# Overlapping the layer norm with the V projection in the attention prologue, with norm and weight-rounding work redistributed across engines

A Trainium2 kernel in raw Bass, reviewed for correctness before it was run.

## The reference

~~~python
import numpy as np
import jax
import jax.numpy as jnp
def _softmax(x, axis=-1):
    return jax.nn.softmax(x, axis=axis)
def _gelu(x):
    return jax.nn.gelu(x, approximate=True)
def _silu(x):
    return jax.nn.silu(x)
def _sigmoid(x):
    return jax.nn.sigmoid(x)
def _layernorm(x, axis=-1, eps=1e-05):
    m = jnp.mean(x, axis=axis, keepdims=True)
    v = jnp.var(x, axis=axis, keepdims=True)
    return (x - m) / jnp.sqrt(v + eps)
def _scatter_add(tgt, idx, src, axis=0):
    return tgt.at[idx].add(src)
def _segment_sum(src, seg, n):
    return jax.ops.segment_sum(src, seg, n)
kernel_name = 'mk_seq_preln_d2_jaxref_r8_7f4aa4'
def setup_inputs(seed: int=0):
    np.random.seed(seed)
    _w = jnp.asarray
    def _L0_attn_setup():
        import math
        import jax, jax.numpy as jnp
        import numpy as np
        HIDDEN = 128
        NUM_HEADS = 16
        NUM_QUERIES = 2
        NUM_Q_HEADS = NUM_HEADS * NUM_QUERIES
        HEAD_DIM = 64
        Q_DIM = NUM_Q_HEADS * HEAD_DIM
        KV_DIM = NUM_HEADS * HEAD_DIM
        BATCH, SEQ = (4, 128)
        def _alibi_slopes(num_heads: int) -> np.ndarray:
            closest_pow2 = 2 ** int(math.floor(math.log2(num_heads)))
            base = 2.0 ** (-2.0 ** (-(math.log2(closest_pow2) - 3)))
            powers = np.arange(1, closest_pow2 + 1, dtype=np.float32)
            slopes = base ** powers
            if closest_pow2 != num_heads:
                extra_base = 2.0 ** (-2.0 ** (-(math.log2(2 * closest_pow2) - 3)))
                extra_powers = np.arange(1, 2 * (num_heads - closest_pow2) + 1, 2, dtype=np.float32)
                slopes = np.concatenate([slopes, extra_base ** extra_powers])
            return slopes[:num_heads].astype(np.float32)
        ALIBI_SLOPES = jnp.asarray(_alibi_slopes(NUM_Q_HEADS))
        key = jax.random.key(seed)
        k1, k2, k3 = jax.random.split(key, 3)
        inputs = jax.random.normal(k1, (BATCH, SEQ, HIDDEN), dtype=jnp.float32)
        W_qkv = jax.random.normal(k2, (HIDDEN, Q_DIM + 2 * KV_DIM), dtype=jnp.float32) * (1.0 / math.sqrt(HIDDEN))
        W_out = jax.random.normal(k3, (Q_DIM, HIDDEN), dtype=jnp.float32) * (1.0 / math.sqrt(Q_DIM))
        return {'inputs': inputs, 'W_qkv': W_qkv, 'W_out': W_out}
    _L0_attn_in = _L0_attn_setup()
    def _L0_ffn_setup():
        import jax, jax.numpy as jnp
        import numpy as np
        DIM = 128
        HIDDEN = 384
        SCALE = 1.0 / 127.0
        def _dequant(w_int, dtype):
            return w_int.astype(dtype) * jnp.asarray(SCALE, dtype)
        key = jax.random.key(seed)
        k_x, k_g, k_u, k_d = jax.random.split(key, 4)
        x = jax.random.normal(k_x, (4, 256, DIM), dtype=jnp.float32)
        w_gate = jax.random.randint(k_g, (HIDDEN, DIM), -127, 128, dtype=jnp.int32)
        w_up = jax.random.randint(k_u, (HIDDEN, DIM), -127, 128, dtype=jnp.int32)
        w_down = jax.random.randint(k_d, (DIM, HIDDEN), -127, 128, dtype=jnp.int32)
        return {'x': x, 'w_gate': w_gate, 'w_up': w_up, 'w_down': w_down}
    _L0_ffn_in = _L0_ffn_setup()
    def _L1_attn_setup():
        import jax, jax.numpy as jnp
        import numpy as np
        DIM = 128
        HEADS = 16
        HEAD_DIM = 64
        key = jax.random.key(seed)
        ks = jax.random.split(key, 6)
        inner = HEADS * HEAD_DIM
        s = 0.02
        return {'x': jax.random.normal(ks[0], (2, 256, DIM), dtype=jnp.float32), 'Wq': jax.random.normal(ks[1], (DIM, inner), dtype=jnp.float32) * s, 'Wk': jax.random.normal(ks[2], (DIM, inner), dtype=jnp.float32) * s, 'Wv': jax.random.normal(ks[3], (DIM, inner), dtype=jnp.float32) * s, 'Wo': jax.random.normal(ks[4], (inner, DIM), dtype=jnp.float32) * s, 'bo': jax.random.normal(ks[5], (DIM,), dtype=jnp.float32) * s}
    _L1_attn_in = _L1_attn_setup()
    def _L1_ffn_setup():
        import jax, jax.numpy as jnp
        import numpy as np
        CAPACITY_FACTOR = 1.25
        key = jax.random.key(seed)
        ks = jax.random.split(key, 6)
        B, S, H, E = (4, 512, 128, 8)
        scale = 1.0 / np.sqrt(H)
        return {'tokens': jax.random.normal(ks[0], (B, S, H), dtype=jnp.float32), 'gate_w': jax.random.normal(ks[1], (E, H), dtype=jnp.float32) * scale, 'w1': jax.random.normal(ks[2], (E, H, H), dtype=jnp.float32) * scale, 'b1': jax.random.normal(ks[3], (E, H), dtype=jnp.float32) * 0.01, 'w2': jax.random.normal(ks[4], (E, H, H), dtype=jnp.float32) * scale, 'b2': jax.random.normal(ks[5], (E, H), dtype=jnp.float32) * 0.01}
    _L1_ffn_in = _L1_ffn_setup()
    _d = {'L0_attn_inputs': _L0_attn_in['inputs'], 'L0_attn_W_qkv': _L0_attn_in['W_qkv'], 'L0_attn_W_out': _L0_attn_in['W_out'], 'L0_ffn_w_gate': _L0_ffn_in['w_gate'], 'L0_ffn_w_up': _L0_ffn_in['w_up'], 'L0_ffn_w_down': _L0_ffn_in['w_down'], 'L1_attn_Wq': _L1_attn_in['Wq'], 'L1_attn_Wk': _L1_attn_in['Wk'], 'L1_attn_Wv': _L1_attn_in['Wv'], 'L1_attn_Wo': _L1_attn_in['Wo'], 'L1_attn_bo': _L1_attn_in['bo'], 'L1_ffn_gate_w': _L1_ffn_in['gate_w'], 'L1_ffn_w1': _L1_ffn_in['w1'], 'L1_ffn_b1': _L1_ffn_in['b1'], 'L1_ffn_w2': _L1_ffn_in['w2'], 'L1_ffn_b2': _L1_ffn_in['b2']}
    _x0 = _d['L0_attn_inputs']
    _d['L0_attn_inputs'] = jax.random.normal(jax.random.fold_in(jax.random.key(seed), 1), (2, 1024, 128), dtype=_x0.dtype)
    del _x0
    return _d
def reference(L0_attn_inputs, L0_attn_W_qkv, L0_attn_W_out, L0_ffn_w_gate, L0_ffn_w_up, L0_ffn_w_down, L1_attn_Wq, L1_attn_Wk, L1_attn_Wv, L1_attn_Wo, L1_attn_bo, L1_ffn_gate_w, L1_ffn_w1, L1_ffn_b1, L1_ffn_w2, L1_ffn_b2):
    def _L0_attn_ref(inputs, W_qkv, W_out):
        import math
        import jax, jax.numpy as jnp
        import numpy as np
        HIDDEN = 128
        NUM_HEADS = 16
        NUM_QUERIES = 2
        NUM_Q_HEADS = NUM_HEADS * NUM_QUERIES
        HEAD_DIM = 64
        Q_DIM = NUM_Q_HEADS * HEAD_DIM
        KV_DIM = NUM_HEADS * HEAD_DIM
        BATCH, SEQ = (4, 128)
        def _alibi_slopes(num_heads: int) -> np.ndarray:
            closest_pow2 = 2 ** int(math.floor(math.log2(num_heads)))
            base = 2.0 ** (-2.0 ** (-(math.log2(closest_pow2) - 3)))
            powers = np.arange(1, closest_pow2 + 1, dtype=np.float32)
            slopes = base ** powers
            if closest_pow2 != num_heads:
                extra_base = 2.0 ** (-2.0 ** (-(math.log2(2 * closest_pow2) - 3)))
                extra_powers = np.arange(1, 2 * (num_heads - closest_pow2) + 1, 2, dtype=np.float32)
                slopes = np.concatenate([slopes, extra_base ** extra_powers])
            return slopes[:num_heads].astype(np.float32)
        ALIBI_SLOPES = jnp.asarray(_alibi_slopes(NUM_Q_HEADS))
        B, S, _ = inputs.shape
        qkv = inputs @ W_qkv
        q = qkv[..., :Q_DIM].reshape(B, S, NUM_Q_HEADS, HEAD_DIM).transpose(0, 2, 1, 3)
        k = qkv[..., Q_DIM:Q_DIM + KV_DIM].reshape(B, S, NUM_HEADS, HEAD_DIM).transpose(0, 2, 1, 3)
        v = qkv[..., Q_DIM + KV_DIM:].reshape(B, S, NUM_HEADS, HEAD_DIM).transpose(0, 2, 1, 3)
        k = jnp.repeat(k, NUM_QUERIES, axis=1)
        v = jnp.repeat(v, NUM_QUERIES, axis=1)
        pos = jnp.arange(S)
        rel = (pos[None, :] - pos[:, None]).astype(jnp.float32)
        bias = ALIBI_SLOPES[:, None, None] * rel[None, :, :]
        scores = jnp.einsum('bhqd,bhkd->bhqk', q, k) / math.sqrt(HEAD_DIM)
        scores = scores + bias[None]
        causal = pos[:, None] >= pos[None, :]
        scores = jnp.where(causal[None, None], scores, -jnp.inf)
        attn = jax.nn.softmax(scores, axis=-1)
        out = jnp.einsum('bhqk,bhkd->bhqd', attn, v)
        out = out.transpose(0, 2, 1, 3).reshape(B, S, Q_DIM)
        return out @ W_out
    def _L0_ffn_ref(x, w_gate, w_up, w_down):
        import jax, jax.numpy as jnp
        import numpy as np
        DIM = 128
        HIDDEN = 384
        SCALE = 1.0 / 127.0
        def _dequant(w_int, dtype):
            return w_int.astype(dtype) * jnp.asarray(SCALE, dtype)
        wg = _dequant(w_gate, x.dtype)
        wu = _dequant(w_up, x.dtype)
        wd = _dequant(w_down, x.dtype)
        gate = jnp.einsum('bsd,hd->bsh', x, wg)
        up = jnp.einsum('bsd,hd->bsh', x, wu)
        h = jax.nn.silu(gate) * up
        return jnp.einsum('bsh,dh->bsd', h, wd)
    def _L1_attn_ref(x, Wq, Wk, Wv, Wo, bo):
        import jax, jax.numpy as jnp
        import numpy as np
        DIM = 128
        HEADS = 16
        HEAD_DIM = 64
        N, S, _ = x.shape
        scale = 1.0 / np.sqrt(HEAD_DIM).astype(np.float32)
        q = (x @ Wq).reshape(N, S, HEADS, HEAD_DIM).transpose(0, 2, 1, 3)
        k = (x @ Wk).reshape(N, S, HEADS, HEAD_DIM).transpose(0, 2, 1, 3)
        v = (x @ Wv).reshape(N, S, HEADS, HEAD_DIM).transpose(0, 2, 1, 3)
        logits = jnp.einsum('nhid,nhjd->nhij', q, k) * scale
        causal = 1000000000.0 * (jnp.tril(jnp.ones((S, S), dtype=logits.dtype)) - 1.0)
        logits = logits + causal[None, None, :, :]
        attn = jax.nn.softmax(logits, axis=-1)
        out = jnp.einsum('nhij,nhjd->nhid', attn, v)
        out = out.transpose(0, 2, 1, 3).reshape(N, S, HEADS * HEAD_DIM)
        return out @ Wo + bo
    def _L1_ffn_ref(tokens, gate_w, w1, b1, w2, b2):
        import jax, jax.numpy as jnp
        import numpy as np
        CAPACITY_FACTOR = 1.25
        B, S, H = tokens.shape
        E = gate_w.shape[0]
        N = B * S
        cap = int(CAPACITY_FACTOR * N / E)
        x = tokens.reshape(N, H)
        probs = jax.nn.softmax(x @ gate_w.T, axis=-1)
        top2_w, top2_idx = jax.lax.top_k(probs, 2)
        a_e = top2_idx.reshape(-1)
        a_w = top2_w.reshape(-1)
        tok_id = jnp.arange(2 * N) // 2
        counts = jnp.bincount(a_e, length=E)
        keep = counts <= cap
        valid = keep[a_e]
        onehot = jax.nn.one_hot(a_e, E, dtype=jnp.int32)
        pos = jnp.take_along_axis(jnp.cumsum(onehot, axis=0) - 1, a_e[:, None], axis=1)[:, 0]
        p = jnp.where(valid, jnp.minimum(pos, cap - 1), cap)
        x_a = x[tok_id]
        buf = jnp.zeros((E, cap + 1, H), dtype=x.dtype).at[a_e, p].set(x_a)
        h = jax.nn.silu(jnp.einsum('ech,efh->ecf', buf, w1) + b1[:, None, :])
        y = jnp.einsum('ecf,egf->ecg', h, w2) + b2[:, None, :]
        contrib = y[a_e, p] * (a_w * valid.astype(x.dtype))[:, None]
        out = contrib.reshape(N, 2, H).sum(axis=1)
        return out.reshape(B, S, H)
    x = L0_attn_inputs
    x = x + _L0_attn_ref(_layernorm(x, axis=-1), L0_attn_W_qkv, L0_attn_W_out)
    x = x + _L0_ffn_ref(_layernorm(x, axis=-1), L0_ffn_w_gate, L0_ffn_w_up, L0_ffn_w_down)
    x = x + _L1_attn_ref(_layernorm(x, axis=-1), L1_attn_Wq, L1_attn_Wk, L1_attn_Wv, L1_attn_Wo, L1_attn_bo)
    x = x + _L1_ffn_ref(_layernorm(x, axis=-1), L1_ffn_gate_w, L1_ffn_w1, L1_ffn_b1, L1_ffn_w2, L1_ffn_b2)
    return x
_drawn_inputs = setup_inputs
def setup_inputs(seed=0):
    import zlib
    import numpy as np
    out = dict(_drawn_inputs(seed))
    spreads = {}
    factors = {'L1_attn_Wq': 32.754,
     'L1_attn_Wk': 32.809,
     'L1_attn_Wv': 32.09,
     'L1_attn_Wo': 31.902,
     'L1_attn_bo': 64.0}
    for name, (base, spread) in spreads.items():
        noise = np.random.default_rng([zlib.crc32(name.encode()), seed]).standard_normal(out[name].shape)
        drawn = base * np.exp(spread * noise) if base else spread * noise
        out[name] = jnp.asarray(drawn.astype(out[name].dtype))
    for name, factor in factors.items():
        out[name] = (out[name] * factor).astype(out[name].dtype)
    return out
~~~

## The kernel before

This version passed the check below.

Parts that the change does not touch are left out, as marked.

~~~python
import numpy as np
import concourse.bass as bass
from concourse import mybir
from contextlib import ExitStack
F32 = mybir.dt.float32
F32R = mybir.dt.float32r
I32 = mybir.dt.int32
ALU = mybir.AluOpType
ACT = mybir.ActivationFunctionType
AX = mybir.AxisListType
P = 128
C = 128
BATCH = 2
SEQ = 1024
TOK = BATCH * SEQ
NT = TOK // P
QT = SEQ // P
D = 64
KVH = 16
FH = 384
E = 8
SCORE_BANKS = [[0], [1], [0], [2], [0, 1], [1, 2], [0, 1], [1, 2]]
LAG = 3
CAP = int(1.25 * TOK / E)
EPS = 1e-5
MASKED = -1e34
LANES = 4
# ... lines 28 to 30 left out
class Core:
    def __init__(self, nc, ctx):
        self.nc = nc
        def sb(name, shape, dt=F32):
            return ctx.enter_context(nc.sbuf_tensor(name, shape, dt))
        def ps(name, cols):
            return ctx.enter_context(nc.psum_tensor(name, [P, cols], F32))
# ... lines 38 to 41 left out
        self.S = [self.scores[:, 0:1024], self.scores[:, 1024:2048]]
        self.TP = [ps("TP0", 512), ps("TP1", 512), self.scores[:, 1536:2048]]
        self.O = ps("O", 512)
        self.PJ = ps("PJ", 512)
def wait_apart(eng, sem, value, passed):
    wait(eng, sem, value)
    if not isinstance(value, int):
        eng.sem_inc(passed, 1)
def wait(eng, sem, value):
    if isinstance(value, int) and value <= 0:
        return
    eng.wait_ge(sem, value)
class Norm:
    def __init__(self, core, ctx, name, exact):
        nc = core.nc
        self.core, self.exact = core, exact
        def sb(n, shape, dt=F32):
            return ctx.enter_context(nc.sbuf_tensor(f"{name}_{n}", shape, dt))
        def sem(n):
            return ctx.enter_context(nc.semaphore(f"{name}_{n}"))
        self.xn = sb("xn", [P, NT, C])
        self.sum = sb("sum", [P, NT])
        self.neg_mean = sb("neg_mean", [P, NT])
        self.squares = sb("squares", [P, NT])
        self.var = sb("var", [P, NT])
        self.std = sb("std", [P, NT])
        self.rstd = sb("rstd", [P, NT])
        self.tmp = sb("tmp", [P, NT])
        if exact:
            self.xT = sb("xT", [P, TOK])
        self.summed = sem("summed")
# ... lines 73 to 78 left out
        self.turned = sem("turned")
        self.rounded = sem("rounded")
        self.split = sem("split")
    STEPS = NT // LANES
    def vector(self, dve, hi=None, lo=None):
        nc, x = self.core.nc, self.core.x
        n = [0]
        def then(ins):
            n[0] += 1
            ins.then_inc(self.dve_done, 1)
            dve.wait_ge(self.dve_done, n[0])
        for g in range(self.STEPS + 1):
            if g < self.STEPS:
                s = slice(g * LANES, (g + 1) * LANES)
                nc.vector.reduce_sum(self.sum[:, s], x[:, s, :], axis=AX.X).then_inc(self.summed, 1)
            if g >= 1:
                s = slice((g - 1) * LANES, g * LANES)
                dve.wait_ge(self.summed, g)
                nc.vector.tensor_scalar(self.neg_mean[:, s], self.sum[:, s], -1.0 / C, None, ALU.mult)\
                    .then_inc(self.mean_ready, 1)
        for half in range(2):
            s = slice(half * NT // 2, (half + 1) * NT // 2)
            dve.wait_ge(self.squared, (half + 1) * self.STEPS // 2)
            nc.vector.tensor_scalar(self.var[:, s], self.squares[:, s], 1.0 / C, EPS, ALU.mult, ALU.add)\
                .then_inc(self.var_ready, 1)
            dve.wait_ge(self.std_ready, half + 1)
            then(nc.vector.reciprocal(self.rstd[:, s], self.std[:, s]))
            then(nc.vector.tensor_tensor(self.tmp[:, s], self.rstd[:, s], self.rstd[:, s], ALU.mult))
            then(nc.vector.tensor_tensor(self.tmp[:, s], self.tmp[:, s], self.var[:, s], ALU.mult))
            then(nc.vector.tensor_scalar(self.tmp[:, s], self.tmp[:, s], -0.5, 1.5, ALU.mult, ALU.add))
            then(nc.vector.tensor_tensor(self.rstd[:, s], self.rstd[:, s], self.tmp[:, s], ALU.mult))
            for t in range(s.start, s.stop):
                tile = nc.vector.tensor_scalar(self.xn[:, t, :], x[:, t, :], self.neg_mean[:, t:t + 1],
                                               self.rstd[:, t:t + 1], ALU.add, ALU.mult)
                if t % LANES == LANES - 1:
                    tile.then_inc(self.xn_ready, 1)
        if not self.exact:
            for g in range(self.STEPS):
                cols = slice(g * 512, (g + 1) * 512)
                dve.wait_ge(self.rounded, g + 1)
                nc.vector.tensor_tensor(lo[:, cols], self.core.TP[g % 2][:], hi[:, cols].bitcast(F32),
                                        ALU.subtract).then_inc(self.split, 1)
    def scalar(self, act, hi=None):
        nc = self.core.nc
        def sqrt(half):
            s = slice(half * NT // 2, (half + 1) * NT // 2)
            act.wait_ge(self.var_ready, half + 1)
            nc.scalar.activation(self.std[:, s], self.var[:, s], ACT.Sqrt).then_inc(self.std_ready, 1)
        for g in range(self.STEPS):
            act.wait_ge(self.mean_ready, g + 1)
            for t in range(g * LANES, (g + 1) * LANES):
                tile = nc.scalar.activation(self.xn[:, t, :], self.core.x[:, t, :], ACT.Square,
                                            bias=self.neg_mean[:, t:t + 1], accum_out=self.squares[:, t:t + 1])
            tile.then_inc(self.squared, 1)
            if g == self.STEPS // 2:
                sqrt(0)
        sqrt(1)
        for g in range(self.STEPS):
            act.wait_ge(self.turned, g + 1)
            out = self.xT if self.exact else hi
            nc.scalar.activation(out[:, g * 512:(g + 1) * 512], self.core.TP[g % 2][:], ACT.Copy)\
                .then_inc(self.rounded, 1)
    def tensor(self, pe):
        nc = self.core.nc
        for g in range(self.STEPS):
            pe.wait_ge(self.xn_ready, g + 1)
            if g >= 2:
                pe.wait_ge(self.rounded if self.exact else self.split, g - 1)
            for n in range(LANES):
                last = nc.tensor.transpose(self.core.TP[g % 2][:, n * P:(n + 1) * P],
                                           self.xn[:, g * LANES + n, :], self.core.ident[:])
            last.then_inc(self.turned, 1)
class Attention:
    def __init__(self, core, ctx, name, nq, w_q, w_k, w_out, slopes):
        nc = core.nc
        self.core, self.nq, self.name = core, nq, name
        self.w_q, self.w_k, self.w_out = w_q, w_k, w_out
        self.alibi = slopes is not None
        self.n = 2 * nq * QT
        self.groups = self.n // 4
        self.chunks = 12 * self.n // QT
        self.parts = 1 + nq
        self.proj = 2 * self.parts
        self.when = {2: [2, 4, 6, 10, 12, 15], 1: [1, 3, 5, 6]}[nq]
        self.weights_step = self.when[-1]
        def sb(n, shape, dt=F32):
            return ctx.enter_context(nc.sbuf_tensor(f"{name}_{n}", shape, dt))
        def sem(n):
            return ctx.enter_context(nc.semaphore(f"{name}_{n}"))
        self.xh = sb("xh", [P, TOK], F32R)
        self.xl = sb("xl", [P, TOK], F32R)
        self.V = sb("V", [P, NT, KVH * D])
        if self.alibi:
            self.rel = sb("rel", [P, SEQ])
            self.slopes = sb("slopes", [P, nq * KVH])
            self.slope = sb("slope", [P, nq])
        self.bias = [sb(f"bias{h}", [P, SEQ]) for h in range(nq if self.alibi else 1)]
        self.raw_qk = sb("raw_qk", [P, self.parts, D])
        self.raw_out = sb("raw_out", [P, nq, C])
# ... lines 178 to 190 left out
        self.pj_done = sem("pj_done")
        self.pj_hi = sem("pj_hi")
        self.pj_lo = sem("pj_lo")
        self.scored = sem("scored")
# ... lines 195 to 204 left out
    def loop_memory(self, ctx):
        nc, name, nq = self.core.nc, self.name, self.nq
        def sb(n, shape, dt=F32):
            return ctx.enter_context(nc.sbuf_tensor(f"{name}_{n}", shape, dt))
# ... lines 209 to 237 left out
    def projections(self, s, last):
# ... lines 239 to 242 left out
        return 1 - phase, self.when.index(k)
    def steps(self, first, last):
        for s in range(self.n + (LAG + 4 if last else 0)):
            def live(k):
# ... lines 247 to 267 left out
    def sync(self, sp):
        with sp.Fori(1, KVH) as j:
            self.load(sp, j)
    def pool_w_lo(self, pool, j, before):
        nc = self.core.nc
        wait(pool, *before)
        wait(pool, self.w_hi, j + 1)
        wait(pool, self.qk_loaded, (j + 1) * 32)
        for twice in range(2):
            last = nc.gpsimd.tensor_tensor(self.w_proj[:, :, 1, twice, :], self.raw_qk[:],
                                           self.w_proj[:, :, 0, twice, :].bitcast(F32), ALU.subtract)
        last.then_inc(self.w_lo, 1)
        return self.w_lo, j + 1
    def pool_bias(self, pool, j, h, freed, count, before):
        nc = self.core.nc
        wait(pool, *before)
        wait_apart(pool, self.maxed, freed, self.pool_passed)
        nc.gpsimd.tensor_copy(self.slope[:, h:h + 1], self.slopes[:, bass.ds(j * self.nq + h, 1)])\
            .then_inc(self.slope_ready, 1)
        wait_apart(pool, self.slope_ready, count, self.pool_passed)
        nc.gpsimd.tensor_tensor(self.bias[h][:], self.rel[:],
                                self.slope[:, h:h + 1].broadcast_to([P, SEQ]), ALU.mult)\
            .then_inc(self.bias_ready, 1)
        return self.bias_ready, count
    def gpsimd(self, pool):
        nc, n, nq = self.core.nc, self.n, self.nq
        PJ = 2 * self.proj
        def v_lo(j, b, count, before):
            wait(pool, *before)
            wait(pool, self.v_hi, count)
            nc.gpsimd.tensor_tensor(self.VS[b][:, :, 1, :], self.V[:, b * QT:(b + 1) * QT, bass.ds(j * D, D)],
                                    self.VS[b][:, :, 0, :].bitcast(F32), ALU.subtract).then_inc(self.v_lo, 1)
            return self.v_lo, count
        def w_o(j, freed, before):
            wait(pool, *before)
            wait(pool, self.out_loaded, (j + 1) * 32)
            wait_apart(pool, self.out_done, freed, self.pool_passed)
            nc.gpsimd.tensor_copy(self.w_o[:], self.raw_out[:]).then_inc(self.w_o_ready, 1)
            return self.w_o_ready, j + 1
        def project_lo(b, m, event, before):
            part, cols = self.part_of(b, m)
            wait(pool, *before)
            wait(pool, self.pj_hi, event + 1)
            if part == 0:
                hi, lo, rows = self.KH[b][:, cols], self.KL[b][:, cols], slice(0, P)
# ... lines 313 to 317 left out
            return self.pj_lo, event + 1
        def turn(i, last, before):
            for s in range(n):
                if pj := self.projections(s, last):
# ... lines 322 to 355 left out
    def scalar(self, act):
        nc, n, nq = self.core.nc, self.n, self.nq
        G, CH, PJ = self.groups, self.chunks, 2 * self.proj
        def v_hi(j, b, freed):
            wait(act, self.valued, freed)
            nc.scalar.activation(self.VS[b][:, :, 0, :], self.V[:, b * QT:(b + 1) * QT, bass.ds(j * D, D)],
                                 ACT.Copy).then_inc(self.v_hi, 1)
        def project_hi(b, m, event, freed, bank=self.core.PJ):
            part, cols = self.part_of(b, m)
# ... lines 365 to 369 left out
            rows = slice(0, P) if part == 0 else slice(D, P)
            nc.scalar.activation(self.pj_copy[m % 2][rows, :], bank[rows, :], ACT.Copy).then_inc(self.pj_hi, 1)
        def round_probs(i, e, c):
            b, h, t = self.place(e)
# ... lines 374 to 379 left out
            nc.scalar.activation(self.PH[g][:, k0:k0 + nk, (t % 4) * P:(t % 4 + 1) * P],
                                 self.core.TP[c % 3][:, 0:nk * P].rearrange("p (k q) -> p k q", q=P),
                                 ACT.Copy).then_inc(self.p_hi, 1)
        def turn(i, first, last):
            for s, live in self.steps(first, last):
                if live(s - LAG):
# ... lines 386 to 395 left out
                if e % 4 == 3 and live(e):
                    q = e // 4
                    wait(act, self.valued, self.at(i, G, q + 1))
                    wait(act, self.out_done, self.at(i, G, q - 1))
                    nc.scalar.activation(self.o_sb[q % 2][:], self.core.O[:], ACT.Copy).then_inc(self.o_copied, 1)
                if pj := self.projections(s, last):
                    phase = s // (n // 2)
# ... lines 403 to 420 left out
    def vector(self, dve):
        nc, n, nq = self.core.nc, self.n, self.nq
        G, CH, PJ = self.groups, self.chunks, 2 * self.proj
        def rest_of_probs(i, e, c):
# ... lines 425 to 430 left out
            nc.vector.tensor_tensor(self.PL[g][:, k0:k0 + nk, cols],
                                    self.core.TP[c % 3][:, 0:nk * P].rearrange("p (k q) -> p k q", q=P),
                                    self.PH[g][:, k0:k0 + nk, cols].bitcast(F32), ALU.subtract).then_inc(self.p_lo, 1)
        def turn(i, first, last):
            for s, live in self.steps(first, last):
                if s < n:
# ... lines 437 to 471 left out
    def tensor(self, pe):
        nc, n, nq = self.core.nc, self.n, self.nq
        G, CH, PJ = self.groups, self.chunks, 2 * self.proj
        def project(b, m, freed, weights, bank=self.core.PJ):
            part, cols = self.part_of(b, m)
            tok = slice(b * SEQ + cols.start, b * SEQ + cols.stop)
            if m == 0:
                wait(pe, self.w_lo, weights)
            wait(pe, self.pj_hi, freed)
            w = [self.w_proj[:, part, k, :, :].rearrange("c a d -> c (a d)") for k in range(2)]
            nc.tensor.matmul(bank[:], w[0], self.xh[:, tok], start=True, stop=False)
            nc.tensor.matmul(bank[:], w[1], self.xh[:, tok], start=False, stop=False)
            nc.tensor.matmul(bank[:], w[0], self.xl[:, tok], start=False, stop=True)\
                .then_inc(self.pj_done, 1)
        def turn_probs(i, e, c):
# ... lines 487 to 490 left out
            for k in range(k0, min(k0 + 4, t + 1)):
                mm = nc.tensor.transpose(self.core.TP[c % 3][:, (k - k0) * P:(k - k0 + 1) * P],
                                         self.prob[e % 4][:, k * P:(k + 1) * P], self.core.ident[:])
            mm.then_inc(self.turned, 1)
        def scores(i, s):
            b, h, t = self.place(s)
            if t == 0:
                wait(pe, self.pj_lo, self.at(i, PJ, self.proj * (1 + b) - 2 * (nq - 1 - h)))
            q = self.Q[b][h][:, t * P:(t + 1) * P]
            for j in sorted(range(len(self.score_banks(s))),
# ... lines 501 to 507 left out
        def values(i, e, first_tile, end_tile):
# ... lines 509 to 515 left out
            for k in range(first_tile, end_tile):
                lo = max(0, k - 4 * g) * P
                v = self.VS[b][:, k, :, :].rearrange("k a d -> k (a d)")
                nc.tensor.matmul(self.core.O[:, lo:512], v, self.PH[g][:, k, lo:512],
                                 start=(k == 0), stop=False)
                mm = nc.tensor.matmul(self.core.O[:, lo:512], v, self.PL[g][:, k, lo:512],
                                      start=False, stop=(k == t))
            if end_tile == t + 1:
                mm.then_inc(self.valued, 1)
        def project_out(i, e):
            b, h, t = self.place(e)
            q = e // 4
            wait(pe, self.o_copied, self.at(i, G, q + 1))
            if e == 3:
                wait(pe, self.w_o_ready, self.at(i, 1, 1))
            for k in range(4):
                mm = nc.tensor.matmul(self.core.O[:, k * C:(k + 1) * C],
                                      self.o_sb[q % 2][:, k * P:(k + 1) * P], self.w_o[:, h, :],
                                      start=True, stop=True)
            mm.then_inc(self.out_done, 1)
        def turn(i, first, last):
            for s, live in self.steps(first, last):
                if live(s - LAG):
                    turn_probs(i, s - LAG, self.first_chunk(s - LAG))
                if s < n:
                    scores(i, s)
                e = s - LAG - 4
                if e % 4 == 3 and live(e):
                    project_out(i, e)
                e = s - LAG - 3
                if e % QT == QT - 1 and live(e):
                    values(i, e, QT // 2, QT)
                if pj := self.projections(s, last):
                    phase = s // (n // 2)
                    project(*pj, self.at(i, PJ, self.proj * (1 + phase) + pj[1]), self.at(i, 1, 1 + phase))
                e = s - LAG - 2
                if e % 4 == 3 and live(e):
                    values(i, e, 0, QT // 2)
                if live(s - LAG):
                    for c in range(self.first_chunk(s - LAG) + 1, self.end_chunk(s - LAG)):
                        turn_probs(i, s - LAG, c)
        for m in range(self.proj):
            project(0, m, m - 2, 1, self.first_bank(m))
        wait(pe, self.pj_hi, self.proj)
        turn(0, True, False)
        with pe.Fori(1, KVH - 1) as i:
            turn(i, False, False)
        turn(KVH - 1, False, True)
def attention_layer(core, name, nq, w_q, w_k, w_v, w_out, slopes, x_in=None, bo=None):
    nc = core.nc
    with ExitStack() as ctx:
        att = Attention(core, ctx, name, nq, w_q, w_k, w_out, slopes)
        with ExitStack() as c1:
            norm = Norm(core, c1, name + "_norm", exact=False)
            wv = c1.enter_context(nc.sbuf_tensor(f"{name}_wv", [P, KVH * D], F32))
            wvh = c1.enter_context(nc.sbuf_tensor(f"{name}_wvh", [P, KVH * D], F32R))
            wvl = c1.enter_context(nc.sbuf_tensor(f"{name}_wvl", [P, KVH * D], F32R))
            bo_row = c1.enter_context(nc.sbuf_tensor(f"{name}_bo", [1, C], F32))
            def sem(n):
                return c1.enter_context(nc.semaphore(f"{name}_{n}"))
            x_loaded, wv_loaded, bo_loaded = sem("x_loaded"), sem("wv_loaded"), sem("bo_loaded")
            wv_hi, wv_lo, const_ready, const_step = sem("wv_hi"), sem("wv_lo"), sem("const_ready"), sem("const_step")
            v_done, v_act, v_dve = sem("v_done"), sem("v_act"), sem("v_dve")
            bo_wide = sem("bo_wide")
            block = c1.enter_context(nc.Block())
            @block.sync
            def _(sp):
                if x_in is not None:
                    for g in range(4):
                        sp.dma_start(core.x[:, 4 * g:4 * g + 4, :],
                                     x_in[4 * g * P:4 * (g + 1) * P, :].rearrange("(n p) c -> p n c", p=P))\
                            .then_inc(x_loaded, 16)
                sp.dma_start(wv[:], w_v).then_inc(wv_loaded, 16)
                att.load(sp, 0)
                if bo is not None:
                    sp.dma_start(bo_row[:], bo.rearrange("(a c) -> a c", a=1)).then_inc(bo_loaded, 16)
            @block.gpsimd
            def _(pool):
                if x_in is not None:
                    nc.gpsimd.memset(core.ident[:], 0.0).then_inc(const_step, 1)
                    nc.gpsimd.memset(core.ones_row[:], 1.0).then_inc(const_step, 1)
                    pool.wait_ge(const_step, 2)
                    nc.gpsimd.affine_select(out=core.ident[:], in_=core.ident[:], compare_op=ALU.not_equal,
                                            fill=1.0, base=0, pattern=[[-1, P]], channel_multiplier=1)\
                        .then_inc(const_ready, 1)
                table = att.rel if att.alibi else att.bias[0]
                if att.alibi:
                    for h in range(att.nq * KVH):
                        nc.gpsimd.memset(att.slopes[:, h:h + 1], float(slopes[h]))
                    nc.gpsimd.iota(table[:], pattern=[[8, SEQ]], base=-8 * (SEQ - P), channel_multiplier=-8,
                                   allow_small_or_imprecise_dtypes=True).then_inc(const_step, 1)
                else:
                    nc.gpsimd.memset(table[:], 0.0).then_inc(const_step, 1)
                pool.wait_ge(const_step, 3 if x_in is not None else 1)
                nc.gpsimd.affine_select(out=table[:], in_=table[:], compare_op=ALU.is_ge, fill=MASKED,
                                        base=SEQ - P, pattern=[[-1, SEQ]], channel_multiplier=1)\
                    .then_inc(const_step, 1)
                before = (const_step, 4 if x_in is not None else 2)
                if att.alibi:
                    before = att.pool_bias(pool, 0, 0, 0, 1, before)
                att.pool_w_lo(pool, 0, before)
            @block.vector
            def _(dve):
                if x_in is not None:
                    dve.wait_ge(x_loaded, 64)
                norm.vector(dve, att.xh, att.xl)
                dve.wait_ge(wv_hi, 1)
                nc.vector.tensor_tensor(wvl[:], wv[:], wvh[:].bitcast(F32), ALU.subtract).then_inc(wv_lo, 1)
                for t in range(NT):
                    dve.wait_ge(v_done, t + 1)
                    nc.vector.tensor_copy(att.V[:, t, 512:1024], core.S[t % 2][:, 512:1024]).then_inc(v_dve, 1)
                if bo is not None:
                    dve.wait_ge(bo_wide, 1)
                    nc.vector.tensor_tensor(core.x[:], core.x[:],
                                            core.PJ[:, 0:C].unsqueeze(1).broadcast_to([P, NT, C]), ALU.add)
            @block.scalar
            def _(act):
                norm.scalar(act, att.xh)
                act.wait_ge(wv_loaded, 16)
                nc.scalar.activation(wvh[:], wv[:], ACT.Copy).then_inc(wv_hi, 1)
                att.act_w_hi(act, 0, 0)
                for t in range(NT):
                    act.wait_ge(v_done, t + 1)
                    nc.scalar.activation(att.V[:, t, 0:512], core.S[t % 2][:, 0:512], ACT.Copy).then_inc(v_act, 1)
            @block.tensor
            def _(pe):
                if x_in is not None:
                    pe.wait_ge(const_ready, 1)
                norm.tensor(pe)
                if bo is not None:
                    pe.wait_ge(bo_loaded, 16)
                    nc.tensor.matmul(core.PJ[:, 0:C], core.ones_row[:], bo_row[:], start=True, stop=True)\
                        .then_inc(bo_wide, 1)
                pe.wait_ge(norm.split, norm.STEPS)
                pe.wait_ge(wv_lo, 1)
                for t in range(NT):
                    if t >= 2:
                        pe.wait_ge(v_act, t - 1)
                        pe.wait_ge(v_dve, t - 1)
                    xh, xl = att.xh[:, t * P:(t + 1) * P], att.xl[:, t * P:(t + 1) * P]
                    for half in range(2):
                        cols = slice(512 * half, 512 * half + 512)
                        out = core.S[t % 2][:, cols]
                        nc.tensor.matmul(out, xh, wvh[:, cols], start=True, stop=False)
                        nc.tensor.matmul(out, xh, wvl[:, cols], start=False, stop=False)
                        mm = nc.tensor.matmul(out, xl, wvh[:, cols], start=False, stop=True)
                    mm.then_inc(v_done, 1)
        with ExitStack() as c2:
            att.loop_memory(c2)
            block = c2.enter_context(nc.Block())
            @block.sync
            def _(sp):
                att.sync(sp)
            @block.gpsimd
            def _(pool):
                att.gpsimd(pool)
            @block.scalar
            def _(act):
                att.scalar(act)
            @block.vector
            def _(dve):
                att.vector(dve)
            @block.tensor
            def _(pe):
                att.tensor(pe)
def feed_forward(core, w_gate, w_up, w_down):
    nc = core.nc
    NF = FH // P
    SCALE = float(np.float32(1.0 / 127.0))
    with ExitStack() as ctx:
        norm = Norm(core, ctx, "ffn_norm", exact=True)
        def sb(n, shape, dt=F32):
            return ctx.enter_context(nc.sbuf_tensor(f"ffn_{n}", shape, dt))
        def sem(n):
            return ctx.enter_context(nc.semaphore(f"ffn_{n}"))
# ... lines 691 to 700 left out
        def _(sp):
            for k, w in enumerate((w_gate, w_up)):
                sp.dma_start(w_int[k][:], w.rearrange("(n f) c -> f n c", f=P)).then_inc(loaded, 16)
            sp.dma_start(w_int[2][:], w_down.rearrange("c (n f) -> c n f", f=P)).then_inc(loaded, 16)
        @block.gpsimd
        def _(pool):
            pool.wait_ge(loaded, 48)
            for k in range(3):
                nc.gpsimd.tensor_scalar(w_f[k][:], w_int[k][:], SCALE, None, ALU.mult).then_inc(dequant, 1)
        @block.tensor
        def _(pe):
            for k in range(3):
# ... lines 713 to 716 left out
                mm.then_inc(turned, 1)
            norm.tensor(pe)
            pe.wait_ge(copied, 3)
            def down(c):
# ... lines 721 to 728 left out
            for c in range(4):
                pe.wait_ge(norm.rounded, c + 1)
                for f in range(NF):
                    u = c * NF + f
                    x = norm.xT[:, c * 512:(c + 1) * 512]
                    if u >= 2:
                        pe.wait_ge(silued, u - 1)
                        pe.wait_ge(hidden, u - 1)
                    nc.tensor.matmul(core.S[u % 2][:, 0:512], w_T[0][:, f, :], x, start=True, stop=True)\
                        .then_inc(gated, 1)
                    nc.tensor.matmul(core.S[u % 2][:, 512:1024], w_T[1][:, f, :], x, start=True, stop=True)\
                        .then_inc(upped, 1)
                if c >= 1:
                    down(c - 1)
            down(3)
        @block.scalar
        def _(act):
            for k in range(3):
                act.wait_ge(turned, k + 1)
                o = 512 * (k // 2)
                nc.scalar.activation(w_T[k][:], core.S[k % 2][:, o:o + FH].rearrange("p (n c) -> p n c", c=P),
                                     ACT.Copy).then_inc(copied, 1)
            norm.scalar(act)
            for u in range(4 * NF):
                act.wait_ge(gated, u + 1)
                if u >= 2:
                    act.wait_ge(hidden, u - 1)
                nc.scalar.activation(silu[u % 2][:], core.S[u % 2][:, 0:512], ACT.Silu).then_inc(silued, 1)
        @block.vector
        def _(dve):
            norm.vector(dve)
            def add(c):
                dve.wait_ge(downed, c + 1)
                x = core.x[:, 4 * c:4 * c + 4, :]
                nc.vector.tensor_tensor(x, core.O[:].rearrange("p (n c) -> p n c", c=C), x, ALU.add)\
                    .then_inc(added, 1)
            for c in range(4):
                for f in range(NF):
# ... lines 767 to 776 left out
def mixture(core, gate_w, w1, b1, w2, b2):
    nc = core.nc
    with ExitStack() as ctx:
        norm = Norm(core, ctx, "moe_norm", exact=True)
        def sb(n, shape, dt=F32):
            return ctx.enter_context(nc.sbuf_tensor(f"moe_{n}", shape, dt))
        factor = sb("factor", [P, NT, E])
        any_kept = sb("any_kept", [1, 1], I32)
        with ExitStack() as c1:
            def sb1(n, shape, dt=F32):
                return c1.enter_context(nc.sbuf_tensor(f"gate_{n}", shape, dt))
            def sem(n):
                return c1.enter_context(nc.semaphore(f"gate_{n}"))
            gw, gwT = sb1("gw", [E, C]), sb1("gwT", [C, E])
            ones = sb1("ones", [P, P])
            order = sb1("order", [P, E])
            probs, left, score = (sb1(n, [P, NT, E]) for n in ("probs", "left", "score"))
            first, second = sb1("first", [P, NT, E]), sb1("second", [P, NT, E])
            most, total = sb1("most", [P, NT]), sb1("total", [P, NT])
            count, keep = sb1("count", [P, E]), sb1("keep", [P, E])
            loaded, consts, gw_turned, gw_copied = sem("loaded"), sem("consts"), sem("gw_turned"), sem("gw_copied")
# ... lines 798 to 801 left out
            def _(sp):
                sp.dma_start(gw[:], gate_w).then_inc(loaded, 16)
            @block.gpsimd
            def _(pool):
                nc.gpsimd.memset(ones[:], 1.0).then_inc(consts, 1)
                nc.gpsimd.iota(order[:], pattern=[[-1, E]], base=E, channel_multiplier=0,
                               allow_small_or_imprecise_dtypes=True).then_inc(consts, 1)
            @block.tensor
            def _(pe):
                pe.wait_ge(loaded, 16)
                nc.tensor.transpose(core.PJ[:, 0:E], gw[:], core.ident[0:E, 0:E]).then_inc(gw_turned, 1)
                norm.tensor(pe)
                pe.wait_ge(gw_copied, 1)
                pe.wait_ge(norm.rounded, norm.STEPS)
                for t in range(NT):
                    mm = nc.tensor.matmul(core.PJ[:, t * E:(t + 1) * E], norm.xT[:, t * P:(t + 1) * P], gwT[:],
                                          start=True, stop=True)
                mm.then_inc(logits_done, 1)
                pe.wait_ge(consts, 2)
                pe.wait_ge(counted, 1)
                nc.tensor.matmul(core.O[:, 0:E], ones[:], count[:], start=True, stop=True).then_inc(summed, 1)
            @block.scalar
            def _(act):
                act.wait_ge(gw_turned, 1)
                nc.scalar.activation(gwT[:], core.PJ[:, 0:E], ACT.Copy).then_inc(gw_copied, 1)
                norm.scalar(act)
                act.wait_ge(shifted, 1)
                nc.scalar.activation(probs[:], left[:], ACT.Exp).then_inc(exped, 1)
            @block.vector
            def _(dve):
                norm.vector(dve)
                n = [0]
                def then(ins):
                    n[0] += 1
                    ins.then_inc(dve_done, 1)
                    dve.wait_ge(dve_done, n[0])
                def by_row(ap):
                    return ap.unsqueeze(2).broadcast_to([P, NT, E])
                def by_expert(ap):
                    return ap.unsqueeze(1).broadcast_to([P, NT, E])
                logits = core.PJ[:, 0:NT * E].rearrange("p (n e) -> p n e", e=E)
                dve.wait_ge(logits_done, 1)
                then(nc.vector.reduce_max(most[:], logits, AX.X))
                nc.vector.tensor_tensor(left[:], logits, by_row(most[:]), ALU.subtract).then_inc(shifted, 1)
                dve.wait_ge(exped, 1)
                then(nc.vector.reduce_sum(total[:], probs[:], AX.X))
# ... lines 848 to 850 left out
                def top(p, out):
# ... lines 852 to 855 left out
                    then(nc.vector.tensor_tensor(out[:], score[:], by_row(most[:]), ALU.is_equal))
                top(probs, first)
                then(nc.vector.scalar_tensor_tensor(out=left[:], in0=first[:], scalar=-2.0, in1=probs[:],
                                                    op0=ALU.mult, op1=ALU.add))
                top(left, second)
                then(nc.vector.tensor_tensor(first[:], first[:], second[:], ALU.add))
                nc.vector.reduce_sum(count[:], first[:].rearrange("p n e -> p e n"), AX.X).then_inc(counted, 1)
                then(nc.vector.tensor_tensor(probs[:], probs[:], first[:], ALU.mult))
                dve.wait_ge(summed, 1)
                then(nc.vector.tensor_scalar(keep[:], core.O[:, 0:E], float(CAP), None, ALU.is_le))
                then(nc.vector.tensor_tensor(factor[:], probs[:], by_expert(keep[:]), ALU.mult))
                then(nc.vector.reduce_max(any_kept[:], keep[0:1, :], AX.X))
        experts(core, norm.xT, factor, any_kept, w1, b1, w2, b2)
def experts(core, xT, factor, any_kept, w1, b1, w2, b2):
    nc = core.nc
    CH = 4
    with ExitStack() as ctx:
        def sb(n, shape, dt=F32):
            return ctx.enter_context(nc.sbuf_tensor(f"exp_{n}", shape, dt))
        def sem(n):
            return ctx.enter_context(nc.semaphore(f"exp_{n}"))
# ... lines 877 to 961 left out
def store(core, out):
    nc = core.nc
    with nc.semaphore("stored") as stored, nc.Block() as block:
# ... lines 965 to 982 left out
_INS = ['L0_attn_inputs', 'L0_attn_W_qkv', 'L0_attn_W_out', 'L0_ffn_w_gate', 'L0_ffn_w_up', 'L0_ffn_w_down',
        'L1_attn_Wq', 'L1_attn_Wk', 'L1_attn_Wv', 'L1_attn_Wo', 'L1_attn_bo',
        'L1_ffn_gate_w', 'L1_ffn_w1', 'L1_ffn_b1', 'L1_ffn_w2', 'L1_ffn_b2']
def kernel(**inputs):
# ... lines 987 to 991 left out
    for name in _INS:
        a = np.ascontiguousarray(inputs[name])
        arrays[name] = a
        aps[name] = nc.dram_tensor(name, a.shape, mybir.dt.from_np(a.dtype), kind="ExternalInput").ap()
    out = nc.dram_tensor("out", (BATCH, SEQ, C), F32, kind="ExternalOutput").ap()
# ... lines 997 to 1000 left out
~~~

## The change

The change shortens the serial prologue of each attention layer. `Norm.vector` issues the second half's variance early and splits the low parts half by half. The tensor engine transposes only the first two groups before it starts the V projection, and fits the other two groups in between V tiles. The split of `wv` into high and low parts moves to GpSimd, and `Norm.scalar` is divided into a statistics part and a `round` part so that the feed-forward and mixture blocks can start their statistics before their weight copies. The wait on the first projections' high parts moves to just before the second score step.

~~~diff
--- before.py
+++ after.py
@@ -95,31 +95,40 @@
                 s = slice((g - 1) * LANES, g * LANES)
                 dve.wait_ge(self.summed, g)
                 nc.vector.tensor_scalar(self.neg_mean[:, s], self.sum[:, s], -1.0 / C, None, ALU.mult)\
                     .then_inc(self.mean_ready, 1)
-        for half in range(2):
+        def var(half):
             s = slice(half * NT // 2, (half + 1) * NT // 2)
             dve.wait_ge(self.squared, (half + 1) * self.STEPS // 2)
             nc.vector.tensor_scalar(self.var[:, s], self.squares[:, s], 1.0 / C, EPS, ALU.mult, ALU.add)\
                 .then_inc(self.var_ready, 1)
+        def scale(half):
+            s = slice(half * NT // 2, (half + 1) * NT // 2)
             dve.wait_ge(self.std_ready, half + 1)
             then(nc.vector.reciprocal(self.rstd[:, s], self.std[:, s]))
             then(nc.vector.tensor_tensor(self.tmp[:, s], self.rstd[:, s], self.rstd[:, s], ALU.mult))
             then(nc.vector.tensor_tensor(self.tmp[:, s], self.tmp[:, s], self.var[:, s], ALU.mult))
             then(nc.vector.tensor_scalar(self.tmp[:, s], self.tmp[:, s], -0.5, 1.5, ALU.mult, ALU.add))
             then(nc.vector.tensor_tensor(self.rstd[:, s], self.rstd[:, s], self.tmp[:, s], ALU.mult))
+            if half == 0:
+                var(1)
             for t in range(s.start, s.stop):
                 tile = nc.vector.tensor_scalar(self.xn[:, t, :], x[:, t, :], self.neg_mean[:, t:t + 1],
                                                self.rstd[:, t:t + 1], ALU.add, ALU.mult)
                 if t % LANES == LANES - 1:
                     tile.then_inc(self.xn_ready, 1)
-        if not self.exact:
-            for g in range(self.STEPS):
-                cols = slice(g * 512, (g + 1) * 512)
-                dve.wait_ge(self.rounded, g + 1)
-                nc.vector.tensor_tensor(lo[:, cols], self.core.TP[g % 2][:], hi[:, cols].bitcast(F32),
-                                        ALU.subtract).then_inc(self.split, 1)
-    def scalar(self, act, hi=None):
+        def rest(g):
+            cols = slice(g * 512, (g + 1) * 512)
+            dve.wait_ge(self.rounded, g + 1)
+            nc.vector.tensor_tensor(lo[:, cols], self.core.TP[g % 2][:], hi[:, cols].bitcast(F32),
+                                    ALU.subtract).then_inc(self.split, 1)
+        var(0)
+        for half in range(2):
+            scale(half)
+            if not self.exact:
+                rest(2 * half)
+                rest(2 * half + 1)
+    def scalar(self, act):
         nc = self.core.nc
         def sqrt(half):
             s = slice(half * NT // 2, (half + 1) * NT // 2)
             act.wait_ge(self.var_ready, half + 1)
@@ -132,16 +141,18 @@
             tile.then_inc(self.squared, 1)
             if g == self.STEPS // 2:
                 sqrt(0)
         sqrt(1)
+    def round(self, act, hi=None):
+        nc = self.core.nc
         for g in range(self.STEPS):
             act.wait_ge(self.turned, g + 1)
             out = self.xT if self.exact else hi
             nc.scalar.activation(out[:, g * 512:(g + 1) * 512], self.core.TP[g % 2][:], ACT.Copy)\
                 .then_inc(self.rounded, 1)
-    def tensor(self, pe):
+    def tensor(self, pe, steps=range(NT // LANES)):
         nc = self.core.nc
-        for g in range(self.STEPS):
+        for g in steps:
             pe.wait_ge(self.xn_ready, g + 1)
             if g >= 2:
                 pe.wait_ge(self.rounded if self.exact else self.split, g - 1)
             for n in range(LANES):
@@ -536,8 +547,10 @@
         def turn(i, first, last):
             for s, live in self.steps(first, last):
                 if live(s - LAG):
                     turn_probs(i, s - LAG, self.first_chunk(s - LAG))
+                if first and s == 1:
+                    wait(pe, self.pj_hi, self.proj)
                 if s < n:
                     scores(i, s)
                 e = s - LAG - 4
                 if e % 4 == 3 and live(e):
@@ -555,9 +568,8 @@
                     for c in range(self.first_chunk(s - LAG) + 1, self.end_chunk(s - LAG)):
                         turn_probs(i, s - LAG, c)
         for m in range(self.proj):
             project(0, m, m - 2, 1, self.first_bank(m))
-        wait(pe, self.pj_hi, self.proj)
         turn(0, True, False)
         with pe.Fori(1, KVH - 1) as i:
             turn(i, False, False)
         turn(KVH - 1, False, True)
@@ -609,19 +621,21 @@
                 pool.wait_ge(const_step, 3 if x_in is not None else 1)
                 nc.gpsimd.affine_select(out=table[:], in_=table[:], compare_op=ALU.is_ge, fill=MASKED,
                                         base=SEQ - P, pattern=[[-1, SEQ]], channel_multiplier=1)\
                     .then_inc(const_step, 1)
-                before = (const_step, 4 if x_in is not None else 2)
+                pool.wait_ge(wv_loaded, 16)
+                nc.gpsimd.tensor_copy(wvh[:], wv[:]).then_inc(wv_hi, 1)
+                pool.wait_ge(wv_hi, 1)
+                nc.gpsimd.tensor_tensor(wvl[:], wv[:], wvh[:].bitcast(F32), ALU.subtract).then_inc(wv_lo, 1)
+                before = (wv_lo, 1)
                 if att.alibi:
                     before = att.pool_bias(pool, 0, 0, 0, 1, before)
                 att.pool_w_lo(pool, 0, before)
             @block.vector
             def _(dve):
                 if x_in is not None:
                     dve.wait_ge(x_loaded, 64)
                 norm.vector(dve, att.xh, att.xl)
-                dve.wait_ge(wv_hi, 1)
-                nc.vector.tensor_tensor(wvl[:], wv[:], wvh[:].bitcast(F32), ALU.subtract).then_inc(wv_lo, 1)
                 for t in range(NT):
                     dve.wait_ge(v_done, t + 1)
                     nc.vector.tensor_copy(att.V[:, t, 512:1024], core.S[t % 2][:, 512:1024]).then_inc(v_dve, 1)
                 if bo is not None:
@@ -629,27 +643,30 @@
                     nc.vector.tensor_tensor(core.x[:], core.x[:],
                                             core.PJ[:, 0:C].unsqueeze(1).broadcast_to([P, NT, C]), ALU.add)
             @block.scalar
             def _(act):
-                norm.scalar(act, att.xh)
+                norm.scalar(act)
+                norm.round(act, att.xh)
                 act.wait_ge(wv_loaded, 16)
-                nc.scalar.activation(wvh[:], wv[:], ACT.Copy).then_inc(wv_hi, 1)
                 att.act_w_hi(act, 0, 0)
                 for t in range(NT):
                     act.wait_ge(v_done, t + 1)
                     nc.scalar.activation(att.V[:, t, 0:512], core.S[t % 2][:, 0:512], ACT.Copy).then_inc(v_act, 1)
             @block.tensor
             def _(pe):
                 if x_in is not None:
                     pe.wait_ge(const_ready, 1)
-                norm.tensor(pe)
+                norm.tensor(pe, range(2))
                 if bo is not None:
                     pe.wait_ge(bo_loaded, 16)
                     nc.tensor.matmul(core.PJ[:, 0:C], core.ones_row[:], bo_row[:], start=True, stop=True)\
                         .then_inc(bo_wide, 1)
-                pe.wait_ge(norm.split, norm.STEPS)
                 pe.wait_ge(wv_lo, 1)
                 for t in range(NT):
+                    if t in (LANES, 2 * LANES):
+                        norm.tensor(pe, [t // LANES + 1])
+                    if t % LANES == 0:
+                        pe.wait_ge(norm.split, t // LANES + 1)
                     if t >= 2:
                         pe.wait_ge(v_act, t - 1)
                         pe.wait_ge(v_dve, t - 1)
                     xh, xl = att.xh[:, t * P:(t + 1) * P], att.xl[:, t * P:(t + 1) * P]
@@ -742,14 +759,15 @@
                     down(c - 1)
             down(3)
         @block.scalar
         def _(act):
+            norm.scalar(act)
             for k in range(3):
                 act.wait_ge(turned, k + 1)
                 o = 512 * (k // 2)
                 nc.scalar.activation(w_T[k][:], core.S[k % 2][:, o:o + FH].rearrange("p (n c) -> p n c", c=P),
                                      ACT.Copy).then_inc(copied, 1)
-            norm.scalar(act)
+            norm.round(act)
             for u in range(4 * NF):
                 act.wait_ge(gated, u + 1)
                 if u >= 2:
                     act.wait_ge(hidden, u - 1)
@@ -821,11 +839,12 @@
                 pe.wait_ge(counted, 1)
                 nc.tensor.matmul(core.O[:, 0:E], ones[:], count[:], start=True, stop=True).then_inc(summed, 1)
             @block.scalar
             def _(act):
+                norm.scalar(act)
                 act.wait_ge(gw_turned, 1)
                 nc.scalar.activation(gwT[:], core.PJ[:, 0:E], ACT.Copy).then_inc(gw_copied, 1)
-                norm.scalar(act)
+                norm.round(act)
                 act.wait_ge(shifted, 1)
                 nc.scalar.activation(probs[:], left[:], ACT.Exp).then_inc(exped, 1)
             @block.vector
             def _(dve):
~~~

## The check

The check is the build for the chip, then a run in the instruction-level simulator with its race detector on. The run must end, and the outputs must be finite and agree with the reference within bounds. The ways it can end:

A. it passes
B. a data race: two accesses to the same memory (SBUF, PSUM or DRAM) that nothing orders, a PSUM bank conflict among them
C. a semaphore race: a wait that different increments can meet, or an increment or clear that is not ordered with a wait and can change what the wait sees
D. deadlock or hang: instructions wait on each other for ever, whether the build finds the cycle, the simulator stops, or the run times out
E. NaN or inf turns up in an output or on the way
F. wrong values: finite, but they differ from the reference by more than the check allows
G. a read of memory that was never written or still holds another tile's data, or an access out of bounds
H. the build refuses the kernel: no space, an operand or instruction that the hardware rules do not allow, or a check of the builder such as low-precision accumulation
I. the chip stops the program with an error

## The review, before the run

Constants: NT = 16, LANES = 4, STEPS = 4.

**Norm statistics: safe.**
- ACT runs squares for g = 0..2, then `sqrt(0)`, which needs `var_ready` 1. DVE's `var(0)` needs only `squared` 2.
- `var(1)` needs `squared` 4. It is issued after the `rstd` chain of half 0, which needs `std_ready` 1, and ACT supplies that before g = 3. There is no cycle.
- ACT's scratch writes to `xn` are covered by the `squared` waits before DVE overwrites `xn`.
- `var[:, s]` is read after `std_ready`, which implies `var_ready`.

**`wv` split on GpSimd: safe.**
- `wvh` is written after `wv_loaded`, and `wvl` after `pool.wait_ge(wv_hi, 1)`. The Trainium skill's "GPSIMD Engine Reference" says consecutive Pool instructions are no barrier between cores; here each core reads only the partitions it wrote itself, and the wait orders the pair in any case.
- `before = (wv_lo, 1)` no longer names the table's `const_step`. The later Pool instruction's completion covers the earlier `affine_select`. The old code relied on the same order for the `slopes` memsets.

**PSUM in the prologue: safe.** `rest(g)` waits for `rounded` g + 1, so ACT has left `TP[g % 2]` before DVE reads it. PE reuses a TP bank only after `split` g - 1.

**Feed-forward and mixture: safe.** The weight transposes precede `norm.tensor(pe)` on PE. ACT's copies precede `norm.round`. `norm.scalar` waits only on DVE.

**The moved `pj_hi` wait.** `scores(0, 0)` now starts with only the `pj_lo` wait, which is 4 of 6 events for nq = 2. Whether it can touch a bank still being read depends on `first_bank`, which is not shown. This is a small race risk, and it comes after the prologue.

**Attention prologue, the least trusted place.** Each engine's stream is traced in order.

PE:
- `norm.tensor(pe, range(2))` raises `turned` to 2.
- t = 0 waits for `wv_lo` and `split` 1, then issues its matmuls. t = 1 follows.
- t = 2 reaches `pe.wait_ge(v_act, t - 1)`, so it needs `v_act` ≥ 1, and then `v_dve` ≥ 1.
- The third group of transposes comes only at t = 4, through `if t in (LANES, 2 * LANES): norm.tensor(pe, [t // LANES + 1])`.

ACT:
- `norm.scalar(act)` finishes, then `norm.round(act, att.xh)` loops over all four groups.
- g = 0 and g = 1 pass. g = 2 executes `act.wait_ge(self.turned, g + 1)`, so it needs `turned` ≥ 3.
- The loop that increments `v_act` follows the whole of `round`.

DVE:
- `scale(0)`, `rest(0)` and `rest(1)` pass, and `scale(1)` raises `xn_ready` to 4.
- `rest(2)` waits for `rounded` ≥ 3, which ACT gives only after `turned` 3. The `v_dve` copies come after `norm.vector`.

PE at t = 2 therefore waits for ACT's first V copy. ACT waits for `turned` 3, and PE would produce that two tiles later. DVE waits for ACT. The values stop at `turned` 2, `rounded` 2, `split` 2, `v_done` 2, `v_act` 0 and `v_dve` 0.

No other instruction increments `turned` or `v_act`. The Trainium skill's "Trainium Architecture — The Big Picture" gives each engine its own instruction stream, synchronised only through semaphores, so ACT cannot skip ahead to the V copies. The old code escaped this because `norm.tensor(pe)` issued all four groups before the V loop.

The cycle does not depend on timing or data. It is met in the first block of the first attention layer, before any loop. No race or illegal operand shows up on the path to it: Pool already wrote rounded subtractions of this kind elsewhere.

A repair has to interleave all three engines. ACT and DVE need their V copies for tiles 0 and 1 between groups 1 and 2 and those for tiles 2..5 between groups 2 and 3, or PE has to issue group 2 before it first waits on `v_act`, and group 3 in step with that.

Chances: A 1%, B 1%, C 1%, D 95%, E 0%, F 0%, G 0%, H 2%, I 0%.

Forecast: D

## The result

The version deadlocked.

~~~text
DeadlockException: Deadlock detected!
simulate(): machine quiescent with 19 timeline(s) still parked — deadlock:
  core 0 I-116: parked on SemWait { wait: SyncWait { sync_type: semaphore, id: 102, ant_name: Some("a0_w_hi"), wait_mode: sem_ge_imm, wait_value: Some(1), wait_reg: None }, receive_overhead_ns: 8 }
  core 0 I-181: parked on SemWait { wait: SyncWait { sync_type: semaphore, id: 133, ant_name: Some("a0_norm_rounded"), wait_mode: sem_ge_imm, wait_value: Some(3), wait_reg: None }, receive_overhead_ns: 7 }
  core 0 I-183: parked on DeviceAcquire { device: Engine { engine: DVE, component: WAIT_STAGE }, role: OTHER, parts: DeviceParts { mask: 65535, mode: 0 } }
  core 0 I-185: parked on DeviceAcquire { device: Engine { engine: DVE, component: WAIT_STAGE }, role: OTHER, parts: DeviceParts { mask: 65535, mode: 0 } }
  core 0 I-187: parked on DeviceAcquire { device: Engine { engine: DVE, component: WAIT_STAGE }, role: OTHER, parts: DeviceParts { mask: 65535, mode: 0 } }
  core 0 I-189: parked on DeviceAcquire { device: Engine { engine: DVE, component: WAIT_STAGE }, role: OTHER, parts: DeviceParts { mask: 65535, mode: 0 } }
  core 0 I-191: parked on DeviceAcquire { device: Engine { engine: DVE, component: WAIT_STAGE }, role: OTHER, parts: DeviceParts { mask: 65535, mode: 0 } }
  core 0 I-193: parked on DeviceAcquire { device: Engine { engine: DVE, component: WAIT_STAGE }, role: OTHER, parts: DeviceParts { mask: 65535, mode: 0 } }
  core 0 I-195: parked on DeviceAcquire { device: Engine { engine: DVE, component: WAIT_STAGE }, role: OTHER, parts: DeviceParts { mask: 65535, mode: 0 } }
  core 0 I-197: parked on DeviceAcquire { device: Engine { engine: DVE, component: WAIT_STAGE }, role: OTHER, parts: DeviceParts { mask: 65535, mode: 0 } }
  core 0 I-205: parked on DeviceAcquire { device: Engine { engine: DVE, component: ISSUE_QUEUE }, role: OTHER, parts: DeviceParts { mask: 65535, mode: 0 } }
  core 0 I-247: parked on SemWait { wait: SyncWait { sync_type: semaphore, id: 132, ant_name: Some("a0_norm_turned"), wait_mode: sem_ge_imm, wait_value: Some(3), wait_reg: None }, receive_overhead_ns: 8 }
  core 0 I-249: parked on DeviceAcquire { device: Engine { engine: Activation, component: WAIT_STAGE }, role: OTHER, parts: DeviceParts { mask: 65535, mode: 0 } }
  core 0 I-251: parked on DeviceAcquire { device: Engine { engine: Activation, component: WAIT_STAGE }, role: OTHER, parts: DeviceParts { mask: 65535, mode: 0 } }
  core 0 I-314: parked on SemWait { wait: SyncWait { sync_type: semaphore, id: 
~~~

## The repair

A later version passed the same check. Against the failing version:

~~~diff
--- before.py
+++ after.py
@@ -656,20 +656,20 @@
                 if x_in is not None:
                     pe.wait_ge(const_ready, 1)
                 norm.tensor(pe, range(2))
                 if bo is not None:
                     pe.wait_ge(bo_loaded, 16)
                     nc.tensor.matmul(core.PJ[:, 0:C], core.ones_row[:], bo_row[:], start=True, stop=True)\
                         .then_inc(bo_wide, 1)
                 pe.wait_ge(wv_lo, 1)
                 for t in range(NT):
-                    if t in (LANES, 2 * LANES):
-                        norm.tensor(pe, [t // LANES + 1])
+                    if t == 2:
+                        norm.tensor(pe, range(2, norm.STEPS))
                     if t % LANES == 0:
                         pe.wait_ge(norm.split, t // LANES + 1)
                     if t >= 2:
                         pe.wait_ge(v_act, t - 1)
                         pe.wait_ge(v_dve, t - 1)
                     xh, xl = att.xh[:, t * P:(t + 1) * P], att.xl[:, t * P:(t + 1) * P]
                     for half in range(2):
                         cols = slice(512 * half, 512 * half + 512)
                         out = core.S[t % 2][:, cols]
~~~

## Why

**The lines.** The fault is in the order of two engine programs in the attention prologue.

- PE, in code order: `norm.tensor(pe, range(2))`, then the V loop. Within the loop, trip t = 2 reaches `pe.wait_ge(v_act, t - 1)`. Only trip t = 4 reaches the third group of transposes, through `if t in (LANES, 2 * LANES): norm.tensor(pe, [t // LANES + 1])`.
- ACT, in code order: `norm.round(act, att.xh)`, which waits for `turned` 1, 2, 3 and 4. Then comes `att.act_w_hi(act, 0, 0)`. Last come the V copies that increment `v_act`.

So PE's wait on `v_act` stands before the transposes that raise `turned` to 3. ACT's wait for `turned` 3 stands before the copies that raise `v_act`. Each engine waits for something the other holds behind its own wait.

**The count.**
1. PE transposes groups 0 and 1: `turned` = 2. ACT rounds them: `rounded` = 2. DVE runs `rest(0)` and `rest(1)`: `split` = 2.
2. PE runs V tiles 0 and 1, which need only `wv_lo` 1 and `split` 1: `v_done` = 2.
3. PE at t = 2 needs `v_act` ≥ 1, which is still 0.
4. ACT needs `turned` ≥ 3, which is still 2. DVE, in `rest(2)`, needs `rounded` ≥ 3, which is still 2.

**The message.** It shows `a0_norm_turned` with `wait_value: Some(3)`, which is ACT in `round` at g = 2. It shows `a0_norm_rounded` with `wait_value: Some(3)`, which is DVE in `rest(2)`. `a0_w_hi` with value 1 is Pool in `pool_w_lo`. That is a bystander: going by its name, `act_w_hi`, whose body is not printed, is where ACT raises it, after `round`. The lines parked on `WAIT_STAGE` and `ISSUE_QUEUE` are instructions queued behind the blocked ones on DVE and ACT.

Pool's position also helps. `pool_w_lo` waits on `before` first, and that chain starts at `(wv_lo, 1)`. PE's wait on `wv_lo` was therefore already satisfied.

**The repair.** The new lines are `if t == 2:` and `norm.tensor(pe, range(2, norm.STEPS))`. They put groups 2 and 3 ahead of the first wait on `v_act`.

Group 2 needs `xn_ready` 3 and `split` 1, and group 3 needs `xn_ready` 4 and `split` 2. DVE supplies these from `scale(1)`, `rest(0)` and `rest(1)`, none of which needs a V copy. `turned` reaches 4, ACT leaves `round`, DVE finishes `rest(3)`, and both reach their V copies. The waits on `split` at t = 4, 8 and 12 can then be met.

This removes the cycle and does not merely silence the check: no wait was dropped or weakened, and the later version passed. V tiles 0 and 1 still come before the last two groups of transposes.

**Unrelated lines.** The repair leaves alone the `wv` split on Pool, the moved `pj_hi` wait, the early `var(1)` and the reordering in the feed-forward and mixture blocks.

**Not settled.** The text breaks off at I-314, so PE's parked wait is not printed. It follows from the code: every earlier PE wait on this path is satisfied by the counts above. How much overlap either version gains is not shown.

## On a chip

The chip would hang too: each engine runs its own stream in order, and these semaphore waits can never be met, whatever the timing. This rests on the code and on the Trainium skill's "Debugging Trainium Hangs", which lists an unsatisfiable set of semaphore waits as a cause of kernel hangs; no chip run is shown.

## The review in hindsight

The review was right. The deciding step was to write out PE, ACT and DVE each in code order and carry the counters to where they stop: "`turned` 2, `rounded` 2, `split` 2, `v_done` 2, `v_act` 0 and `v_dve` 0". The tool's two printed norm waits, `a0_norm_turned` 3 and `a0_norm_rounded` 3, agree with that state.

It also named the reason the old code was safe: all four groups of transposes came before the V loop. The second repair it offered, issuing group 2 before the first wait on `v_act` and group 3 along with it, is in substance the one that passed. Its sentence "A repair has to interleave all three engines" was too strong: the repair changed PE's order alone.

One omission is small. The review did not follow Pool to its own stop at `a0_w_hi`, which is the first line of the tool's list and could distract a reader who takes that line for the cause. Pool waits there because ACT's `act_w_hi` comes after `round`.

## What to carry to other kernels

When work on one engine is interleaved to gain overlap, write out every partner engine's program in its own order and check that each can reach the increment the moved code now waits for. Here PE was interleaved, while ACT and DVE still finished all four norm groups before their first V copy.

With two buffers in rotation and trips counted from 0, the first reuse wait comes at trip 2. Any producer step that the partner needs before it frees the first buffer must be issued before that wait.

In a deadlock listing, separate the waits that form the cycle from those that only depend on it; the first line printed here was a bystander.
